# A change to a kernel

A Trainium2 kernel in Tile. Each change is traced through the code before it is run; then its result is given, and at the end why.

## The kernel

This version passes the check below. Parts that the changes do not touch are left out, as marked.

~~~python
import math
from contextlib import ExitStack, contextmanager
import concourse.bass as bass
import concourse.tile as tile
from concourse import bass_isa, mybir
from concourse.masks import make_identity
from concourse._compat import with_exitstack
F32 = mybir.dt.float32
BF16 = mybir.dt.bfloat16
F16 = mybir.dt.float16
F8 = mybir.dt.float8e4
I32 = mybir.dt.int32
I8 = mybir.dt.int8
I16 = mybir.dt.int16
U8 = mybir.dt.uint8
AF = mybir.ActivationFunctionType
ALU = mybir.AluOpType
AX = mybir.AxisListType
PSUM = bass.MemoryType.PSUM
DRAM = bass.MemoryType.DRAM
RMAX = bass_isa.ReduceOp.max
P = 128
N = 4096
NB = N // P
D = 64
G = 512
NG = N // G
GB = G // P
JT = 4
NQ = NB // JT
ALPHA = 0.2
LN_EPS = 1e-5
EXP_CAP = 87.0
# ... lines 34 to 50 left out
EDGES4 = 0x38383838
SHIFT_Z = 40.0
VAL = float(1 << 14)
LO = float(1 << 11)
DVE_STEP = 6
SPREAD = 18.0
# ... lines 57 to 78 left out
):
    nc = tc.nc
    NH, F, O = W_sp.shape[0] + W_int.shape[0], W_sp.shape[1], W_sp.shape[2]
    HS = W_sp.shape[0]
# ... lines 83 to 89 left out
    npool = ctx.enter_context(tc.tile_pool(name="nodes", bufs=1))
    spool = ctx.enter_context(tc.tile_pool(name="small", bufs=2))
    apool = ctx.enter_context(tc.tile_pool(name="adj", bufs=3))
    ident = cpool.tile([P, P], F32, name="ident")
    make_identity(nc, ident)
    ones = cpool.tile([P, P], F32, name="ones")
# ... lines 96 to 115 left out
    def over(col, width):
        return col.unsqueeze(2).to_broadcast([P, col.shape[1], width])
    def small(name, width=NB):
        return spool.tile([P, width], F32, name=name, tag=name)
    def layernorm_relu():
        with tc.tile_pool(name="ln", bufs=1) as wide:
            layernorm_relu_in(wide)
    def layernorm_relu_in(wide):
        mean = small("ln_mean")
# ... lines 125 to 131 left out
        nc.scalar.activation(var, var, AF.Sqrt, bias=eps_t, scale=1.0 / D)
# ... lines 133 to 136 left out
        ps = pool.tile([P, G], F32, name="tr", tag="misc")
# ... lines 138 to 141 left out
        ps = pool.tile([P, G], F32, name="row", tag="misc")
# ... lines 143 to 150 left out
        st = pool.tile([width, G], F32, name="sums", tag="sums", bufs=2)
        nc.scalar.copy(st, acc)
        ps = ps_pool.tile([P, GB, width], F32, name="sumsT", tag="misc")
# ... lines 154 to 174 left out
                pr = work.tile([P, G], F32, name="pr", tag="pr", bufs=4)
# ... lines 176 to 186 left out
        em = work.tile([P, GB, heads], F32, name="em", tag="em", bufs=2)
# ... lines 188 to 204 left out
        t = spool.tile([P, G], F32, name="srow", tag="srow")
        nc.vector.tensor_scalar(t, ps, cmax, EXP_CAP, ALU.add, ALU.min)
        nc.scalar.activation(dst, t, AF.Exp, scale=1.0 - ALPHA)
    with ExitStack() as l0:
        lp = l0.enter_context(tc.tile_pool(name="l0", bufs=1))
# ... lines 210 to 232 left out
            ps_acc = ha.enter_context(tc.tile_pool(name="ps_acc", bufs=6, space=PSUM))
# ... lines 234 to 282 left out
            pss = ps.tile([P, HO], F32, name="pss", tag="misc")
# ... lines 284 to 286 left out
            Y = hp.tile([P, NB, NH, O1], F32, name="Y")
# ... lines 288 to 326 left out
                    ps_acc.tile([P, G], F32, name=f"acc{k}", tag="acc") for k in range(NH // 2)
# ... lines 328 to 385 left out
            ps_acc = oa.enter_context(tc.tile_pool(name="ps_oacc", bufs=2, space=PSUM))
            ps = oa.enter_context(tc.tile_pool(name="ps_omisc", bufs=4, space=PSUM))
            wsum = spool.tile([P, D], F32, name="wsum")
# ... lines 389 to 391 left out
            pss = ps.tile([P, D], F32, name="psso", tag="misc")
# ... lines 393 to 416 left out
    with ExitStack() as l1:
        lp = l1.enter_context(tc.tile_pool(name="l1", bufs=1))
        wide = l1.enter_context(tc.tile_pool(name="l1wide", bufs=2))
        work = l1.enter_context(tc.tile_pool(name="l1work", bufs=3))
        ps_acc = l1.enter_context(tc.tile_pool(name="ps_vacc", bufs=2, space=PSUM))
        ps_dist = l1.enter_context(tc.tile_pool(name="ps_dist", bufs=2, space=PSUM))
        ps = l1.enter_context(tc.tile_pool(name="ps_l1", bufs=2, space=PSUM))
# ... lines 424 to 462 left out
        pc = lp.tile([P, NB], F32, name="pc")
# ... lines 464 to 472 left out
        nc.scalar.activation(la, zn, AF.Ln, bias=one_t, scale=1.0)
# ... lines 474 to 488 left out
        for dst, scale, fill in (
            (XA, 1.0, lambda t: (nc.vector.memset(t[:, :, D], 1.0),
                                 nc.vector.tensor_copy(t[:, :, D + 1], a))),
            (LDn, m2c, lambda t: (nc.vector.memset(t[:, :, D], 1.0),
                                  nc.vector.tensor_scalar(t[:, :, D + 1], a, c2, None, ALU.mult))),
            (LDs, -2.0, lambda t: (nc.vector.tensor_copy(t[:, :, D], a),
# ... lines 495 to 508 left out
        HT = 2
# ... lines 510 to 520 left out
                        dm = work.tile([P, HT, G], F32, name="dm", tag="dm")
                        dd = work.tile([P, HT, G], F32, name="dd", tag="dd")
# ... lines 523 to 526 left out
                            pn = ps_dist.tile([P, G], F32, name="pn", tag="pn")
                            nc.tensor.matmul(pn, lhsT=LDn[:, js], rhs=XA[:, gi], start=True, stop=True)
                            pd = ps_dist.tile([P, G], F32, name="pd", tag="pd")
# ... lines 530 to 606 left out
        lp = l2.enter_context(tc.tile_pool(name="l2", bufs=1))
        work = l2.enter_context(tc.tile_pool(name="l2work", bufs=2))
        ps_acc = l2.enter_context(tc.tile_pool(name="ps_nacc", bufs=2, space=PSUM))
        ps = l2.enter_context(tc.tile_pool(name="ps_l2", bufs=3, space=PSUM))
        w2 = lp.tile([2 * D, D], F32, name="w2")
# ... lines 612 to 637 left out
            pz = ps.tile([P, GB, D], F32, name="pz", tag="misc")
# ... lines 639 to 658 left out
    with ExitStack() as l3:
        lp = l3.enter_context(tc.tile_pool(name="l3", bufs=1))
        work = l3.enter_context(tc.tile_pool(name="l3work", bufs=3))
        ps_acc = l3.enter_context(tc.tile_pool(name="ps_sacc", bufs=2, space=PSUM))
        ps = l3.enter_context(tc.tile_pool(name="ps_l3", bufs=2, space=PSUM))
# ... lines 664 to 678 left out
        after = lp.tile([P, P], BF16, name="after")
# ... lines 680 to 696 left out
        for g in range(NG):
            acc = ps_acc.tile([D, G], F32, name="sacc", tag="sacc")
# ... lines 699 to 701 left out
                m = work.tile([P, JT, G], BF16, name="m3", tag="m3")
# ... lines 703 to 763 left out
):
    nc = tc.nc
    NH, F, O = W_sp.shape[0] + W_int.shape[0], W_sp.shape[1], W_sp.shape[2]
    HS = W_sp.shape[0]
# ... lines 768 to 771 left out
    HO = NH * O
    D1 = D + 1
    fpool = top.enter_context(tc.tile_pool(name="flag", bufs=1))
    again = fpool.tile([P, 1], I32, name="again")
    ctx = ExitStack()
    cpool = ctx.enter_context(tc.tile_pool(name="const", bufs=1))
    npool = ctx.enter_context(tc.tile_pool(name="nodes", bufs=1))
    spool = ctx.enter_context(tc.tile_pool(name="small", bufs=2))
    dram = ctx.enter_context(tc.tile_pool(name="scratch", bufs=1, space=DRAM))
    ident = cpool.tile([P, P], F32, name="ident")
    make_identity(nc, ident)
    ones = cpool.tile([P, P], F32, name="ones")
    nc.vector.memset(ones, 1.0)
    consts = cpool.tile([P, 8], F32, name="consts")
    const_names = []
    def const(value, name):
        t = consts[:, len(const_names) : len(const_names) + 1]
        const_names.append(name)
# ... lines 790 to 792 left out
    neg1_t = const(-1.0, "neg1_t")
    one_t = const(1.0, "one_t")
    xs_t = const(0.5 * XS * LN2, "xs_t")
    nxs_t = const(-0.5 * XS * LN2, "nxs_t")
    up_t = const(SHIFT_Z, "up_t")
    dn_t = const(-SHIFT_Z, "dn_t")
    x = npool.tile([P, NB, D], F32, name="x")
    halves = [slice(b, b + NB // 2) for b in range(0, NB, NB // 2)]
    def load_x(form="(b p) f -> p b f"):
        for bs in halves:
# ... lines 803 to 809 stand in the diff
            t,
            adjT[q * JT * P : (q + 1) * JT * P, g * G : (g + 1) * G].rearrange(
                "(t p) i -> p t i", p=P
            ),
        )
        return t
    def over(col, width):
        return col.unsqueeze(2).to_broadcast([P, col.shape[1], width])
    def count_odd(pool, c):
        raw = pool.tile([P, HW], F32, name="raw", tag="raw", bufs=2)
        nc.sync.dma_start(raw, adjT[c % NB * P : (c % NB + 1) * P, c // NB * HW : (c // NB + 1) * HW])
        nc.vector.scalar_tensor_tensor(
            raw, raw, 0.0, raw, ALU.is_gt, ALU.not_equal, accum_out=bad[:, c : c + 1]
        )
    todo = iter(range(2 * NB))
    def small(name, width=NB):
        return spool.tile([P, width], F32, name=name, tag=name)
    def layernorm_relu(pool=None, tag="wide"):
        with ExitStack() as ln:
            wide = pool or ln.enter_context(tc.tile_pool(name="ln", bufs=1))
            for bs in halves:
                nb = bs.stop - bs.start
                hb = h[:, bs]
                mean = small("ln_mean", nb)
                nc.vector.tensor_reduce(mean, x[:, bs], AX.X, ALU.add)
                nc.vector.tensor_scalar(mean, mean, 1.0 / D, None, ALU.mult)
                nc.vector.tensor_tensor(hb, x[:, bs], over(mean, D), ALU.subtract)
# ... lines 837 to 839 left out
                nc.vector.tensor_reduce(var, sq, AX.X, ALU.add)
                nc.scalar.activation(var, var, AF.Sqrt, bias=eps_t, scale=1.0 / D)
                nc.vector.reciprocal(var, var)
                nc.vector.tensor_tensor(hb, hb, over(var, D), ALU.mult)
                nc.vector.tensor_scalar(hb, hb, 0.0, None, ALU.max)
    def transpose_to(dst, src, cols, pool, engine_copy):
        ps = pool.tile([P, G], F32, name="tr", tag="misc")
        for b, s in enumerate(src):
            nc.tensor.transpose(ps[:cols, b * P : (b + 1) * P], s, ident)
        engine_copy(dst, ps[:cols, : len(src) * P])
    def row_of(cols, pool):
        ps = pool.tile([P, G], F32, name="row", tag="misc")
# ... lines 852 to 859 left out
        st = pool.tile([width, G], F32, name="sums", tag="sums", bufs=2)
        nc.scalar.copy(st, acc)
        ps = ps_pool.tile([P, GB, width], F32, name="sumsT", tag="misc")
# ... lines 863 to 873 left out
    with ExitStack() as l0:
        lp = l0.enter_context(tc.tile_pool(name="l0", bufs=1))
        who = lp.tile([P, NB, D + 2], F32, name="who")
# ... lines 877 to 894 left out
        def feature_loads(hp):
            FT_all = lp.tile([P, N], F32, name="FT")
            FT = FT_all[0:K0]
# ... lines 898 to 944 left out
        mask_d = [
            [dram.tile([P, JT, HW], U8, name=f"edges{q}_{hf}") for hf in range(2)]
            for q in range(NQ)
        ]
        ea = l0.enter_context(ExitStack())
        noedge_d = [
            [dram.tile([P, JT, HW], U8, name=f"noedge{q}_{hf}") for hf in range(2)]
            for q in range(NQ)
        ]
# ... lines 954 to 969 left out
        def split16(hi, lo, src, tmp):
            nc.scalar.copy(hi, src)
            nc.vector.tensor_tensor(tmp, src, hi, ALU.subtract)
            nc.scalar.activation(lo, tmp, AF.Copy, scale=LO)
        def splitb(parts, src, tmp):
            nc.scalar.copy(parts[0], src)
            nc.vector.tensor_tensor(tmp, src, parts[0], ALU.subtract)
            nc.scalar.copy(parts[1], tmp)
            nc.vector.tensor_tensor(parts[2], tmp, parts[1], ALU.subtract)
        def col_maxs(m, n, name):
            full = lp.tile([P, n], F32, name=name)
            nc.gpsimd.partition_all_reduce(full, m, P, RMAX)
            return full
        done_at = []
        @contextmanager
        def behind(*marks):
            with ExitStack() as e:
                for i in marks:
                    e.enter_context(tc.issue_after(i))
                yield
        @contextmanager
        def in_order():
            traced = nc.cur_bb.bb.instructions
            mark = traced[-1]
            yield
            start = next(k for k in reversed(range(len(traced))) if traced[k] is mark) + 1
            last = {}
            for i in traced[start:]:
                if i.engine in (nc.vector.engine, nc.scalar.engine, nc.tensor.engine):
                    if i.engine in last:
                        tc.add_manual_dep(
                            i,
                            last[i.engine].name,
                            mybir.DependencyInfo(
                                mybir.DependencyClass.NoSync, mybir.DependencyReason.DATA
                            ),
                            reason="in_order",
                        )
                    last[i.engine] = i
        def staggered(*streams):
            live, left = [], list(streams)
            while live or left:
                if left:
                    live.append(left.pop(0))
                live = [g for g in live if next(g, g) is not g]
        def split_edges(pool, srow, negs, edges, n, step=DVE_STEP, others=True, bufs=2):
            w = srow.shape[1]
            at = []
            st = pool.tile([P, 2, w], I8, name="st", tag="st", bufs=2)
            for i in range(2):
                if (n + i) % step == step - 1:
                    nc.vector.tensor_scalar(
                        st[:, i, :].bitcast(U8), srow, negs[:, i : i + 1], EDGE, ALU.is_gt, ALU.mult
                    )
                else:
                    at.append(
                        nc.scalar.activation(
                            st[:, i, :], srow, AF.Sign, bias=negs[:, i : i + 1], scale=-1.0
                        )
                    )
            B = pool.tile([P, 2, w], U8, name="B", tag="B", bufs=bufs)
            at.append(
                nc.vector.tensor_tensor(
                    B.bitcast(I32), st.bitcast(I32), edges.bitcast(I32), ALU.bitwise_and
                )
            )
            done_at[:] = [i.ins for i in at[-2:]]
            if not others:
                return B.bitcast(F8), None
            C = pool.tile([P, 2, w], U8, name="C", tag="C", bufs=2)
            nc.vector.tensor_tensor(C.bitcast(I32), B.bitcast(I32), edges.bitcast(I32), ALU.bitwise_xor)
            return B.bitcast(F8), C.bitcast(F8)
        MB = 4 * O
        fold_f = lp.tile([P, 4, NH], F32, name="fold_f")
        idq = ident.rearrange("p (q c h) -> p q c h", q=4, c=4)
# ... lines 1045 to 1055 left out
        fz = lp.tile([P, 2, NB, NH], F32, name="fz")
        fd = lp.tile([P, NB, NH, 6], BF16, name="fd")
        Z_d = dram.tile([NB // 4, P, (NH - 1) * 4 * O], F32, name="Z_d")
        vpool = ea.enter_context(tc.tile_pool(name="values", bufs=2))
# ... lines 1060 to 1105 left out
        with ExitStack() as pa:
            hp = pa.enter_context(tc.tile_pool(name="prep", bufs=1))
            work = pa.enter_context(tc.tile_pool(name="pwork", bufs=2))
            ps = pa.enter_context(tc.tile_pool(name="ps_prep", bufs=2, space=PSUM))
            ps2 = pa.enter_context(tc.tile_pool(name="ps_prep2", bufs=2, space=PSUM))
# ... lines 1111 to 1150 left out
            srow0 = vpool.tile([P, HW], F32, name="srow", tag="srow")
            now = value_tiles()
            with in_order():
# ... lines 1154 to 1167 left out
                tm = spool.tile([P, NH], F32, name="tm")
# ... lines 1169 to 1180 left out
                for g in range(HW // G):
                    pr = (ps, ps2)[g % 2].tile([P, G], F32, name="psr", tag="misc")
                    nc.tensor.matmul(
                        pr, lhsT=srep, rhs=FT[:, g * G : (g + 1) * G], start=True, stop=True
# ... lines 1185 to 1188 left out
                pzs = [work.tile([P, NB // 2, O], F32, name="pz", tag="pz") for _ in halves]
                fss = [work.tile([P, NB, NH], F32, name="fs", tag="fs") for _ in range(2)]
                staggered(
# ... lines 1192 to 1194 left out
                    value_part(0, *now, halves[0], z0[:, halves[0]], 1, z0[:, halves[0]]),
                )
                denominators(0, now[0])
                staggered(
                    value_part(0, *now, halves[1], z0[:, halves[1]], 0, pzs[1]),
                    value_part(0, *now, halves[1], z0[:, halves[1]], 1, z0[:, halves[1]]),
# ... lines 1201 to 1204 left out
                nc.scalar.activation(wn[:, :, 0:HS], wn[:, :, 0:HS], AF.Exp, scale=1.0 - ALPHA)
                nc.scalar.activation(
                    wn[:, :, HS:], wn[:, :, HS:], AF.Exp, scale=1.0 - ALPHA, bias=dn_t
                )
                sr = x_flat[:, 0 : 2 * G].rearrange("p (k i) -> p k i", k=2)
                for k in range(2):
                    pr = ps.tile([P, G], F32, name="prs", tag="misc")
                    for q in range(4):
                        g = k * 4 + q
                        nc.tensor.matmul(
                            pr[q * O : (q + 1) * O, :],
# ... lines 1216 to 1220 left out
                    nc.scalar.copy(sr[:, k, :], pr)
                pss = ps.tile([P, HO], F32, name="pss", tag="misc")
                nc.tensor.matmul(pss, lhsT=frep, rhs=rhq, start=True, stop=True)
                mean = work.tile([P, NH, O], F32, name="mean", bufs=1)
                nc.vector.tensor_scalar(
                    mean, pss.rearrange("p (h o) -> p h o", o=O), rows, None, ALU.mult
                )
                nc.scalar.copy(meanq[:, :, 0, :], mean)
                nc.vector.tensor_tensor(meanq[:, :, 1, :], mean, meanq[:, :, 0, :], ALU.subtract)
                tn = spool.tile([P, NH], F32, name="tn")
                nc.vector.tensor_reduce(tn, nt.rearrange("p b h -> p h b"), AX.X, ALU.max)
# ... lines 1232 to 1238 stand in the diff
                    sr[q * O : q * O + NH],
                )
        with ExitStack() as ha:
            hp = ha.enter_context(tc.tile_pool(name="heads", bufs=2))
            work = ha.enter_context(tc.tile_pool(name="hwork", bufs=1))
            ps_acc2 = ha.enter_context(tc.tile_pool(name="ps_acc2", bufs=1, space=PSUM))
            ps = ha.enter_context(tc.tile_pool(name="ps_misc", bufs=2, space=PSUM))
            ps_acc = ha.enter_context(tc.tile_pool(name="ps_acc", bufs=1, space=PSUM))
            def other_products(k):
                Z = (h, x)[k // 2 % 2].rearrange("p b d -> p (b d)").rearrange(
                    "p (s i) -> p s i", s=2
                )[:, k % 2, 0 : (NH - 1) * 4 * O]
                for b in range(0, 4, 2):
                    pw = ps.tile([P, 2, NH - 1, O], F32, name="pwh", tag="misc")
# ... lines 1253 to 1261 left out
                    (nc.vector.tensor_copy if b else nc.scalar.copy)(
# ... lines 1263 to 1269 left out
            pending = None
            for hf in range(2):
                if hf == 1:
                    mres = []
                    for q in range(NQ):
                        m = mpool.tile([P, JT, HW], U8, name="mres", tag="mres")
                        nc.sync.dma_start(m, mask_d[q][1])
                        mres.append(m)
                fme = work.tile([P, NH, HB], F32, name="fme", tag="fme")
                emh = work.tile([P, HB], F32, name="emh", tag="emh")
                em4 = work.tile([P, G], F16, name="em4", tag="em4")
                for hd in range(NH):
                    first = hd == 0
                    srow = srow0
                    if hf or hd:
                        srow = vpool.tile([P, HW], F32, name="srow", tag="srow")
# ... lines 1286 to 1314 left out
                    accB, accC = (
# ... lines 1316 to 1319 left out
                    parts = [(accB, yb[:, c]) for c in range(3)]
                    if spatial:
                        parts = [(a, yb[:, c].bitcast(F16)) for c, a in enumerate((accB, accL))]
                    parts.append((accD, yb[:, len(parts)]))
                    def add_up(acc, values, moving, start, stop):
                        for k in range(NS):
                            ins = nc.tensor.matmul(
# ... lines 1327 to 1333 left out
                    if first:
                        dm = ps.tile([P, G], F32, name="dm", tag="misc")
                    for j0 in range(0, NB, 2):
                        q = j0 // JT
                        t0 = j0 % JT
                        if spatial:
                            whole = j0 // 2 % 3 > 0
                        else:
                            whole = j0 // 2 % (5 if hf else 2) == 1
                        edges = mres[q][:, t0 : t0 + 2, :]
# ... lines 1344 to 1438 left out
                    ev = by_g
# ... lines 1440 to 1446 left out
                    def finish_unit(hf=hf, hd=hd, ev=ev, fme=fme):
                        wh = wn[:, hf * HB : (hf + 1) * HB, hd]
                        num = x.rearrange("p b d -> p (b d)").rearrange("p (b c) -> p b c", b=HB)
                        nm = work.tile([P, HB, O], F32, name="nm", tag="nm")
                        rd = work.tile([P, HB], F32, name="rd", tag="rd", bufs=2)
# ... lines 1452 to 1480 left out
                        nc.vector.tensor_tensor(
                            nm, nm, rd.unsqueeze(2).to_broadcast([P, HB, O]), ALU.mult
                        )
                        ng = by_g[:, 3].rearrange("p (b o) -> p b o", o=O)
                        nc.scalar.activation(ng, nm, AF.Relu, scale=-1.0)
                        nc.scalar.activation(ng, ng, AF.Exp, scale=-1.0)
                        nc.vector.scalar_tensor_tensor(
                            num[:, :, (hd % 4) * O : (hd % 4 + 1) * O], ng, -1.0, nm, ALU.add, ALU.max
# ... lines 1489 to 1492 left out
                        for bq in range(NS):
                            hT = by_g[:, 3]
                            transpose_to(
                                hT, [num[:, bq * GB + b, :] for b in range(GB)], P, ps, nc.scalar.copy
                            )
                            pw = ps.tile([P, GB, D + 2], F32, name="pwho", tag="misc")
# ... lines 1499 to 1506 left out
                            ws = who[:, hf * HB + bq * GB : hf * HB + (bq + 1) * GB, :]
                            if c == 0:
                                nc.vector.tensor_copy(ws, pw)
                            else:
                                nc.vector.tensor_tensor(ws, ws, pw, ALU.add)
                    pending = finish_unit
            pending()
        ea.close()
        load_x()
        HO2 = N // 4
        NK = HO2 // G
        OB = HO2 // P
# ... lines 1519 to 1730 stand in the diff
    KA = D + 2
    def scalar_tile(name):
        return lp.tile([P, 1], F32, name=name)
    rt, rabs, sqc, cc = (scalar_tile(n) for n in ("rt", "rabs", "sqc", "cc"))
    nc.gpsimd.dma_start(rt, r_in.unsqueeze(0).to_broadcast([P, 1]))
    nc.vector.scalar_tensor_tensor(rabs, rt, -1.0, rt, ALU.mult, ALU.max)
    nc.vector.reciprocal(sqc, rabs)
    nc.vector.tensor_tensor(cc, rt, rt, ALU.mult)
    nc.vector.reciprocal(cc, cc)
    c2, m2c, cneg, lnr, bz, be, maxn, hrow = (
# ... lines 1741 to 1757 left out
    def dot(wide, pool, a, b, name):
# ... lines 1759 to 1761 left out
        nc.vector.tensor_reduce(s, t, AX.X, ALU.add)
# ... lines 1763 to 1768 left out
    with tc.tile_pool(name="l1wide", bufs=2) as wide:
        a = dot(wide, lp, h, h, "a")
        pc = lp.tile([P, NB], F32, name="pc")
# ... lines 1772 to 1780 left out
        nc.scalar.activation(la, zn, AF.Ln, bias=one_t, scale=1.0)
# ... lines 1782 to 1820 left out
    def pairs_fast(es, VQ):
# ... lines 1822 to 1834 left out
        with ExitStack() as ss:
            wide = ss.enter_context(tc.tile_pool(name="pfwide", bufs=2))
# ... lines 1837 to 1937 left out
            def factors(batch):
                tc.keep_in_program_order(
                    nc.scalar.preload_act_table_set("natural_log_exp_and_others")
                )
                for job in batch:
                    act(tiles[job][1], tiles[job][1], AF.Ln, scale=2.0**-XS)
                for job in batch:
                    at, xt = tiles[job]
                    root = work.tile([P, GB, G], F32, name="root", tag="root", bufs=1)
                    act(root, xt, AF.Exp, scale=0.5, bias=xs_t)
                    nc.vector.tensor_tensor(at, at, root, ALU.add)
                    act(xt, xt, AF.Exp, scale=-0.5, bias=nxs_t)
                for job in batch:
                    at, xt = tiles[job]
                    act(at, at, AF.Ln, bias=one_t, scale=1.0)
                    nc.vector.scalar_tensor_tensor(at, at, TMAX, xt, ALU.min, ALU.mult)
# ... lines 1954 to 2380 left out
~~~

## The check

Each version is built for the chip and then run in the instruction-level simulator with its race detector on. The run must end, and the outputs must be finite and agree with the reference within bounds. A version can fail by a data race, a semaphore race, a deadlock, NaN or inf, wrong values, a read of memory that it has not written, or a refusal by the build. The simulator fills memory that was never written with NaN and refuses most reads of bytes that still belong to an earlier tile. Tile gives a tile its slot at its first write; tiles of one tag take their slots in the order in which the code first writes them, while other ready work may be reordered; a deadlock over slots is found when the kernel is built.

## Change 1, to the kernel above

~~~diff
--- before.py
+++ after.py
@@ -803,7 +803,7 @@
             nc.sync.dma_start(x[:, bs], x_in.rearrange(form, p=P)[:, bs])
     load_x("(p b) f -> p b f")
     h = npool.tile([P, NB, D], F32, name="h")
-    bad = npool.tile([P, 2 * NB + 1], F32, name="bad")
+    bad = npool.tile([P, 2 * NB + 2], F32, name="bad")
     def load_adj(apool, g, q):
         t = apool.tile([P, JT, G], F32, name="adj", tag="adj")
         nc.sync.dma_start(
@@ -1232,7 +1232,7 @@
                 tn = col_maxs(tn, NH, "tmin")
                 nc.vector.tensor_tensor(tn, tn, cm[:, 0, :], ALU.add)
                 nc.vector.tensor_scalar(tn, tn, SPREAD, None, ALU.is_gt)
-                nc.vector.tensor_reduce(bad[:, 2 * NB :], tn[:, 0:HS], AX.X, ALU.max)
+                nc.vector.tensor_reduce(bad[:, 2 * NB : 2 * NB + 1], tn[:, 0:HS], AX.X, ALU.max)
             for q in range(4):
                 nc.sync.dma_start(
                     srow_d.rearrange("h (k q i) -> h q k i", k=2, q=4)[:, q],
@@ -1519,212 +1519,242 @@
         with ExitStack() as ob:
             hp = ob.enter_context(tc.tile_pool(name="outatt", bufs=1))
             work = ob.enter_context(tc.tile_pool(name="owork", bufs=2))
-            ps_acc = ob.enter_context(tc.tile_pool(name="ps_oacc", bufs=7, space=PSUM))
-            ps = ob.enter_context(tc.tile_pool(name="ps_omisc", bufs=1, space=PSUM))
-            tm = spool.tile([P, 1], F32, name="otm")
-            nc.vector.tensor_reduce(tm, who[:, :, D + 1], AX.X, ALU.max)
-            omax = col_maxs(tm, 1, "omax")
-            pr = ps.tile([NB, P], F32, name="pro", tag="misc")
-            nc.tensor.transpose(pr, who[:, :, D], ident)
+            ps_acc = ob.enter_context(tc.tile_pool(name="ps_oacc", bufs=6, space=PSUM))
+            ps = ob.enter_context(tc.tile_pool(name="ps_omisc", bufs=2, space=PSUM))
+            vals = who[:, :, 0:D]
+            tcol = who[:, :, D + 1]
+            nto = hp.tile([P, NB], F32, name="nto")
+            wno = hp.tile([P, NB], F32, name="wno")
+            td = hp.tile([P, NB], F32, name="td")
+            fz = hp.tile([P, 2, NB], F32, name="fzo")
+            Qo = hp.tile([P, 1], F32, name="Qo")
             ro = hp.tile([NB, P], F32, name="ro")
-            nc.scalar.copy(ro, pr)
+            srow = hp.tile([P, N], F32, name="srowo")
             orow_d = dram.tile([1, N], F32, name="orow_d")
-            nc.sync.dma_start(orow_d.rearrange("o (b p) -> (o b) p", b=NB), ro)
-            srow = hp.tile([P, N], F32, name="srowo")
-            nc.sync.dma_start(srow, orow_d.to_broadcast([P, N]))
-            nto = hp.tile([P, NB], F32, name="nto")
-            nc.vector.tensor_scalar(nto, who[:, :, D + 1], -1.0, None, ALU.mult)
-            wno = hp.tile([P, NB], F32, name="wno")
-            nc.vector.tensor_scalar(wno, who[:, :, D], omax, EXP_CAP, ALU.add, ALU.min)
-            nc.scalar.activation(wno, wno, AF.Exp, scale=1.0 - ALPHA, bias=dn_t)
-            td = hp.tile([P, NB], F32, name="td")
-            nc.vector.tensor_scalar(td, who[:, :, D + 1], omax, None, ALU.subtract)
-            fz = hp.tile([P, 2, NB], F32, name="fzo")
-            nc.scalar.activation(fz[:, 0], td, AF.Exp, bias=up_t)
-            nc.scalar.activation(fz[:, 1], td, AF.Exp, scale=ALPHA)
-            MO = 3 * D + 6
-            YB = hp.tile([P, NB, MO], BF16, name="YBo")
+            YB = hp.tile([P, NB, 2, D], F16, name="YBo")
             YC = hp.tile([P, NB, 2, D], F16, name="YCo")
-            YDo = hp.tile([P, NB, O], BF16, name="YDo")
-            nc.vector.memset(YDo, 0.0)
-            for i in range(2):
-                fs = work.tile([P, NB], F32, name="fso", tag="fso")
-                nc.vector.tensor_scalar(fs, fz[:, i], VAL, None, ALU.mult)
-                splitb([YB[:, :, 3 * D + 3 * i + c] for c in range(3)], fs, fs)
-            nc.vector.tensor_copy(YDo[:, :, 0:3], YB[:, :, 3 * D + 3 :])
-            mm = spool.tile([P, 2], F32, name="mm")
-            nc.vector.tensor_reduce(mm[:, 0:1], who[:, :, 0:D], AX.XY, ALU.max)
-            nc.vector.tensor_reduce(mm[:, 1:2], who[:, :, 0:D], AX.XY, ALU.min)
-            nc.vector.tensor_scalar(mm[:, 1:2], mm[:, 1:2], -1.0, None, ALU.mult)
-            m1 = spool.tile([P, 1], F32, name="m1")
-            nc.vector.tensor_reduce(m1, mm, AX.X, ALU.max)
-            Mo = col_maxs(m1, 1, "Mo")
-            nc.vector.tensor_scalar(Mo, Mo, 1e-30, None, ALU.max)
-            Qo = hp.tile([P, 1], F32, name="Qo")
-            nc.vector.reciprocal(Qo, Mo)
-            nc.vector.tensor_scalar(Qo, Qo, VAL, None, ALU.mult)
-            wsum = spool.tile([P, D], F32, name="wsum")
-            nc.vector.tensor_reduce(
-                wsum, who[:, :, 0:D].rearrange("p b d -> p d b"), AX.X, ALU.add
-            )
-            pss = ps.tile([P, D], F32, name="psso", tag="misc")
-            nc.tensor.matmul(pss, lhsT=ones, rhs=wsum, start=True, stop=True)
-            mean = hp.tile([P, D], F32, name="omean")
-            nc.vector.tensor_scalar(mean, pss, Qo, 1.0 / N, ALU.mult, ALU.mult)
-            mhl = hp.tile([P, 2, D], F16, name="mhlo")
-            split16(mhl[:, 0], mhl[:, 1], mean, mean)
+            YD1 = hp.tile([P, NB, O], BF16, name="YD1")
+            YD2 = hp.tile([P, NB, O], BF16, name="YD2")
+            nc.gpsimd.memset(YD1, 0.0)
+            nc.gpsimd.memset(YD2, 0.0)
             meano = hp.tile([P, NK, 2, D], F16, name="meano")
-            nc.vector.memset(meano, 0.0)
-            for k in range(NK):
-                nc.scalar.copy(meano[k * O : k * O + 1, k], mhl[k * O : k * O + 1])
-            OG = 8
-            for b0 in range(0, NB, OG):
-                bs = slice(b0, b0 + OG)
-                for i in range(2):
-                    fq = work.tile([P, OG], F32, name="fq", tag="fq")
-                    nc.vector.tensor_scalar(fq, fz[:, i, bs], Qo, None, ALU.mult)
-                    pz = work.tile([P, OG, D], F32, name="pzo", tag="pzo")
-                    nc.vector.tensor_tensor(pz, who[:, bs, 0:D], over(fq, D), ALU.mult)
-                    if i == 0:
-                        splitb([YB[:, bs, c * D : (c + 1) * D] for c in range(3)], pz, pz)
-                    else:
-                        split16(YC[:, bs, 0, :], YC[:, bs, 1, :], pz, pz)
-            M1 = MO - P
             fold_1 = hp.tile([P, D], F32, name="fold_1")
             nc.vector.tensor_tensor(fold_1, ident[:, 0:D], ident[:, D:], ALU.add)
-            fold_2 = hp.tile([P, D + 2], F32, name="fold_2")
-            nc.vector.tensor_copy(fold_2[:, 0:D], ident[:, 0:D])
-            for i in range(2):
-                nc.vector.tensor_reduce(
-                    fold_2[:, D + i : D + i + 1],
-                    ident[:, D + 3 * i : D + 3 * i + 3],
-                    AX.X,
-                    ALU.add,
-                )
             fold_3 = hp.tile([P, D], F32, name="fold_3")
             nc.vector.scalar_tensor_tensor(
                 fold_3, ident[:, D:], 1.0 / LO, ident[:, 0:D], ALU.mult, ALU.add
             )
-            fold_4 = hp.tile([P, 4], F32, name="fold_4")
-            nc.vector.tensor_reduce(
-                fold_4, ident.rearrange("p (q c) -> p q c", q=4)[:, :, 0:3], AX.X, ALU.add
-            )
-            for u in range(4):
-                us = slice(u * HO2, (u + 1) * HO2)
-                hs = slice((u % 2) * HO2, (u % 2 + 1) * HO2)
-                acc1, acc2, accC = (
-                    [ps_acc.tile([P, G], F32, name="acco", tag="acc") for _ in range(NK)]
-                    for _ in range(3)
-                )
-                dm = ps_acc.tile([P, G], F32, name="dmo", tag="acc")
-                for q in range(NQ):
-                    if q % 2 == 0:
-                        count_odd(work, next(todo))
-                    m = work.tile([P, JT, HO2], U8, name="mo", tag="mo", bufs=3)
-                    nc.sync.dma_start(m, mask_d[q][u // 2][:, :, hs])
-                    nm = work.tile([P, JT, HO2], U8, name="nmo8", tag="nmo8")
+            fold_4 = hp.tile([P, 3, NK], F32, name="fold_4")
+            idq = ident.rearrange("p (q c) -> p q c", q=4)
+            for i in range(2):
+                nc.vector.tensor_reduce(
+                    fold_4[:, i], idq[:, 0:NK, 3 * i : 3 * i + 3], AX.X, ALU.add
+                )
+            nc.vector.tensor_reduce(fold_4[:, 2], idq[:, NK:, 0:3], AX.X, ALU.add)
+            mx = spool.tile([P, 2, 4], F32, name="mx")
+            m3 = spool.tile([P, 4], F32, name="m3")
+            for i, bs in enumerate(halves):
+                nc.vector.tensor_reduce(mx[:, i, 0:1], tcol[:, bs], AX.X, ALU.max)
+                nc.vector.tensor_reduce(mx[:, i, 1:2], tcol[:, bs], AX.X, ALU.min)
+                nc.vector.tensor_reduce(mx[:, i, 2:3], vals[:, bs], AX.XY, ALU.max)
+                nc.vector.tensor_reduce(mx[:, i, 3:4], vals[:, bs], AX.XY, ALU.min)
+            with in_order():
+                pr = ps.tile([NB, P], F32, name="pro", tag="misc")
+                nc.tensor.transpose(pr, who[:, :, D], ident)
+                nc.scalar.copy(ro, pr)
+                nc.sync.dma_start(orow_d.rearrange("o (b p) -> (o b) p", b=NB), ro)
+                for u in range(4):
+                    us = slice(u * HO2, (u + 1) * HO2)
+                    nc.sync.dma_start(srow[:, us], orow_d[:, us].to_broadcast([P, HO2]))
+                for i in range(2):
                     nc.vector.tensor_scalar(
-                        nm.bitcast(I32), m.bitcast(I32), EDGES4, None, ALU.bitwise_xor
-                    )
-                    nc.gpsimd.dma_start(noedge_d[q][u // 2][:, :, hs], nm)
-                    for t in range(JT):
-                        j = q * JT + t
-                        fl = dict(start=(j == 0), stop=(j == NB - 1))
-                        if t % 2 == 0:
-                            Bs, Cs = split_edges(
-                                work, srow[:, us], nto[:, j : j + 2], m[:, t : t + 2, :], j
-                            )
-                        B, C = Bs[:, t % 2], Cs[:, t % 2]
-                        for k in range(NK):
-                            ks = slice(k * G, (k + 1) * G)
-                            nc.tensor.matmul(acc1[k], lhsT=YB[:, j, 0:P], rhs=B[:, ks], **fl)
-                            nc.tensor.matmul(acc2[k][0:M1, :], lhsT=YB[:, j, P:], rhs=B[:, ks], **fl)
-                            nc.tensor.matmul(
-                                accC[k],
-                                lhsT=YC[:, j].rearrange("p s d -> p (s d)"),
-                                rhs=C[:, ks],
-                                start=(j == 0),
-                                stop=False,
-                            )
-                    for t in range(JT):
-                        j = q * JT + t
-                        for k in range(NK):
-                            nc.tensor.matmul(
-                                dm[k * O : (k + 1) * O, :],
-                                lhsT=YDo[:, j, :],
-                                rhs=m[:, t, k * G : (k + 1) * G].bitcast(F8),
-                                start=(j == 0),
-                                stop=(j == NB - 1),
-                            )
-                DM = NK * O
-                dsum = work.tile([P, G], F32, name="dsumo", tag="dsumo")
-                nc.vector.tensor_copy(dsum[0:DM], dm[0:DM])
-                em4 = work.tile([P, G], F16, name="em4o", tag="em4o")
-                nc.vector.tensor_scalar(em4[0:DM], dsum[0:DM], 0.0, None, ALU.is_equal)
-                for k in range(NK):
-                    nc.tensor.matmul(
-                        accC[k],
-                        lhsT=meano[0:DM, k].rearrange("p s d -> p (s d)"),
-                        rhs=em4[0:DM],
-                        start=False,
-                        stop=True,
-                    )
-                pd = ps.tile([P, GB, NK], F32, name="pdo", tag="misc")
+                        mx[:, i, 1::2], mx[:, i, 1::2], -1.0, None, ALU.mult
+                    )
+                nc.vector.tensor_tensor(m3, mx[:, 0], mx[:, 1], ALU.max)
+                m3 = col_maxs(m3, 4, "omax")
+                Mo = lp.tile([P, 1], F32, name="Mo")
+                nc.vector.tensor_scalar(nto, tcol, -1.0, None, ALU.mult)
+                nc.vector.tensor_scalar(td, tcol, m3[:, 0:1], None, ALU.subtract)
+                nc.scalar.activation(fz[:, 0], td, AF.Exp)
+                nc.scalar.activation(fz[:, 1], td, AF.Exp, scale=ALPHA)
+                nc.vector.tensor_tensor(Mo, m3[:, 2:3], m3[:, 3:4], ALU.max)
+                nc.vector.tensor_scalar(Mo, Mo, 1e-30, None, ALU.max)
+                nc.vector.reciprocal(Qo, Mo)
+                nc.vector.tensor_scalar(Qo, Qo, VAL, None, ALU.mult)
+                def parts(g, i):
+                    bs = slice(g * NB // 4, (g + 1) * NB // 4)
+                    fq = work.tile([P, NB // 4], F32, name="fq", tag="fq")
+                    nc.vector.tensor_scalar(fq, fz[:, i, bs], Qo, None, ALU.mult)
+                    pz = work.tile([P, NB // 4, D], F32, name="pzo", tag="pzo")
+                    nc.vector.tensor_tensor(pz, vals[:, bs], over(fq, D), ALU.mult)
+                    yield 1
+                    y = (YB, YC)[i]
+                    nc.scalar.copy(y[:, bs, 0], pz)
+                    yield 1
+                    nc.vector.tensor_tensor(y[:, bs, 1] if i else pz, pz, y[:, bs, 0], ALU.subtract)
+                    yield 1
+                    if i == 0:
+                        nc.scalar.activation(y[:, bs, 1], pz, AF.Copy, scale=LO)
+                        yield 1
+                def factors(i):
+                    fs = work.tile([P, NB], F32, name="fso", tag="fso")
+                    nc.vector.tensor_scalar(fs, fz[:, i], VAL, None, ALU.mult)
+                    yield 1
+                    p3 = [YD1[:, :, 3 * i + c] for c in range(3)]
+                    for c in range(2):
+                        nc.scalar.copy(p3[c], fs)
+                        yield 1
+                        nc.vector.tensor_tensor(fs if c == 0 else p3[2], fs, p3[c], ALU.subtract)
+                        yield 1
+                staggered(parts(0, 0), parts(0, 1), factors(0), factors(1))
+                nc.vector.tensor_copy(YD2[:, :, 0:3], YD1[:, :, 3:6])
+                for g in range(1, 4):
+                    staggered(parts(g, 0), parts(g, 1))
+                nc.vector.tensor_scalar(
+                    wno, who[:, :, D], m3[:, 0:1], EXP_CAP, ALU.add, ALU.min
+                )
+                nc.scalar.activation(wno, wno, AF.Exp, scale=1.0 - ALPHA)
+                wsum = spool.tile([P, D], F32, name="wsum")
+                nc.vector.tensor_reduce(wsum, vals.rearrange("p b d -> p d b"), AX.X, ALU.add)
+                pss = ps.tile([P, D], F32, name="psso", tag="misc")
+                nc.tensor.matmul(pss, lhsT=ones, rhs=wsum, start=True, stop=True)
+                mean = hp.tile([P, NK, D], F32, name="omean")
+                nc.vector.tensor_scalar(mean[:, 0], pss, Qo, 1.0 / N, ALU.mult, ALU.mult)
+                for k in reversed(range(NK)):
+                    r = (NK + k) * O
+                    nc.vector.tensor_scalar(
+                        mean[:, k], mean[:, 0], ident[:, r : r + 1], None, ALU.mult
+                    )
+                nc.scalar.copy(meano[:, :, 0, :], mean)
+                nc.vector.tensor_tensor(
+                    meano[:, :, 1, :], mean, meano[:, :, 0, :], ALU.subtract
+                )
+                sp = spool.tile([P, 1], F32, name="spo")
+                nc.vector.tensor_tensor(sp, m3[:, 0:1], m3[:, 1:2], ALU.add)
+                nc.vector.tensor_scalar(bad[:, 2 * NB + 1 :], sp, SPREAD, None, ALU.is_gt)
+            def finish_unit(u, evs):
+                evD, evB, evC = evs[0], evs[1 : 1 + NK], evs[1 + NK :]
+                w2 = wno[:, u * OB : (u + 1) * OB].rearrange("p (k b) -> p b k", k=NK)
+                pd = ps.tile([P, GB, 3, NK], F32, name="pdo", tag="misc")
                 for b in range(GB):
                     nc.tensor.matmul(
-                        pd[:, b],
-                        lhsT=dsum[0:DM, b * P : (b + 1) * P],
-                        rhs=fold_4[0:DM, 0:NK],
+                        pd[:, b].rearrange("p i k -> p (i k)"),
+                        lhsT=evD[:, b * P : (b + 1) * P],
+                        rhs=fold_4.rearrange("p i k -> p (i k)"),
                         start=True,
                         stop=True,
                     )
-                fmo = work.tile([P, NK, GB], F32, name="fmo", tag="fmo")
-                nc.vector.tensor_copy(fmo.rearrange("p k b -> p b k"), pd)
-                w2 = wno[:, u * OB : (u + 1) * OB]
-                rd = work.tile([P, NK, GB], F32, name="rdo", tag="rdo")
-                nc.vector.tensor_scalar(rd, fmo, 0.0, VAL, ALU.is_equal, ALU.mult)
-                nc.vector.tensor_tensor(rd, rd, fmo, ALU.add)
-                evs = []
-                for i, acc in enumerate(acc1 + acc2 + accC):
-                    ev = work.tile([P, G], F32, name="evo", tag="evo", bufs=6)
-                    r = M1 if i // NK == 1 else P
-                    (nc.vector.tensor_copy if i % 2 else nc.scalar.copy)(ev[0:r], acc[0:r])
-                    evs.append(ev)
+                rd = work.tile([P, GB, NK], F32, name="rdo", tag="rdo")
+                dk = work.tile([P, GB, NK], F32, name="dko", tag="dko")
+                nc.vector.tensor_scalar(rd, pd[:, :, 2], 0.0, VAL, ALU.is_equal, ALU.mult)
+                nc.vector.tensor_tensor(rd, rd, pd[:, :, 2], ALU.add)
+                nc.vector.tensor_tensor(dk, pd[:, :, 0], w2, ALU.mult)
+                nc.vector.tensor_tensor(dk, dk, pd[:, :, 1], ALU.subtract)
+                nc.vector.tensor_tensor(dk, dk, rd, ALU.add)
+                nc.vector.tensor_scalar(dk, dk, 1e-30, None, ALU.max)
+                nc.vector.reciprocal(dk, dk)
+                nc.vector.tensor_scalar(dk, dk, Mo, None, ALU.mult)
                 for k in range(NK):
                     nm = work.tile([P, GB, D], F32, name="nmo", tag="nmo")
-                    pn = ps.tile([P, GB, D + 2], F32, name="pno", tag="misc")
-                    for b in range(GB):
-                        bs = slice(b * P, (b + 1) * P)
-                        nc.tensor.matmul(
-                            pn[:, b, :], lhsT=evs[NK + k][0:M1, bs], rhs=fold_2[0:M1], start=True, stop=False
-                        )
-                        nc.tensor.matmul(
-                            pn[:, b, 0:D], lhsT=evs[k][:, bs], rhs=fold_1, start=False, stop=True
-                        )
-                    wk = w2[:, k * GB : (k + 1) * GB]
-                    nc.vector.tensor_tensor(nm, pn[:, :, 0:D], over(wk, D), ALU.mult)
-                    dk = work.tile([P, GB], F32, name="dko", tag="dko")
-                    nc.vector.tensor_tensor(dk, pn[:, :, D], wk, ALU.mult)
-                    nc.vector.tensor_tensor(dk, dk, pn[:, :, D + 1], ALU.subtract)
-                    nc.vector.tensor_tensor(dk, dk, rd[:, k, :], ALU.add)
-                    nc.vector.tensor_scalar(dk, dk, 1e-30, None, ALU.max)
-                    nc.vector.reciprocal(dk, dk)
-                    nc.vector.tensor_scalar(dk, dk, Mo, None, ALU.mult)
-                    pc = ps.tile([P, GB, D], F32, name="pco", tag="misc")
-                    for b in range(GB):
-                        nc.tensor.matmul(
-                            pc[:, b, :],
-                            lhsT=evs[2 * NK + k][:, b * P : (b + 1) * P],
-                            rhs=fold_3,
-                            start=True,
-                            stop=True,
-                        )
-                    nc.vector.tensor_tensor(nm, nm, pc, ALU.add)
-                    nc.vector.tensor_tensor(nm, nm, over(dk, D), ALU.mult)
+                    for ev, fold, first in ((evB[k], fold_3, True), (evC[k], fold_1, False)):
+                        pn = ps.tile([P, GB, D], F32, name="pno", tag="misc")
+                        for b in range(GB):
+                            nc.tensor.matmul(
+                                pn[:, b, :],
+                                lhsT=ev[:, b * P : (b + 1) * P],
+                                rhs=fold,
+                                start=True,
+                                stop=True,
+                            )
+                        if first:
+                            nc.vector.tensor_tensor(nm, pn, over(w2[:, :, k], D), ALU.mult)
+                        else:
+                            nc.vector.tensor_tensor(nm, nm, pn, ALU.add)
+                    nc.vector.tensor_tensor(nm, nm, over(dk[:, :, k], D), ALU.mult)
                     nc.scalar.activation(nm, nm, AF.Tanh)
                     b0 = u * OB + k * GB
                     xg = x[:, b0 : b0 + GB, :]
                     nc.vector.tensor_tensor(xg, xg, nm, ALU.add)
+            pending = None
+            for u in range(4):
+                us = slice(u * HO2, (u + 1) * HO2)
+                hs = slice((u % 2) * HO2, (u % 2 + 1) * HO2)
+                accB, accC = (
+                    [ps_acc.tile([P, G], F32, name="acco", tag="acc") for _ in range(NK)]
+                    for _ in range(2)
+                )
+                dd = ps_acc.tile([P, G], F32, name="ddo", tag="acc")
+                for q in range(NQ):
+                    if q % 4 == 0:
+                        count_odd(work, next(todo))
+                    m = work.tile([P, JT, HO2], U8, name="mo", tag="mo", bufs=3)
+                    nc.sync.dma_start(m, mask_d[q][u // 2][:, :, hs])
+                    nm8 = work.tile([P, JT, HO2], U8, name="nmo8", tag="nmo8")
+                    nc.vector.tensor_scalar(
+                        nm8.bitcast(I32), m.bitcast(I32), EDGES4, None, ALU.bitwise_xor
+                    )
+                    nc.gpsimd.dma_start(noedge_d[q][u // 2][:, :, hs], nm8)
+                    B2 = []
+                    for t in range(0, JT, 2):
+                        j0 = q * JT + t
+                        B, C = split_edges(
+                            work, srow[:, us], nto[:, j0 : j0 + 2], m[:, t : t + 2, :], j0, NB + 1, True, 4
+                        )
+                        B2.append(B)
+                        for acc, Y, E in ((accB, YB, B), (accC, YC, C)):
+                            for i in range(2):
+                                j = j0 + i
+                                for k in range(NK):
+                                    sums = nc.tensor.matmul(
+                                        acc[k],
+                                        lhsT=Y[:, j].rearrange("p s d -> p (s d)"),
+                                        rhs=E[:, i, k * G : (k + 1) * G],
+                                        start=j == 0,
+                                        stop=acc is accB and j == NB - 1,
+                                    )
+                    with behind(sums.ins):
+                        for t in range(JT):
+                            j = q * JT + t
+                            fl = dict(start=(j == 0), stop=(j == NB - 1))
+                            for k in range(NK):
+                                ks = slice(k * G, (k + 1) * G)
+                                nc.tensor.matmul(
+                                    dd[k * O : (k + 1) * O, :],
+                                    lhsT=YD1[:, j],
+                                    rhs=B2[t // 2][:, t % 2, ks],
+                                    **fl,
+                                )
+                                nc.tensor.matmul(
+                                    dd[(NK + k) * O : (NK + k + 1) * O, :],
+                                    lhsT=YD2[:, j],
+                                    rhs=m[:, t, ks].bitcast(F8),
+                                    **fl,
+                                )
+                    if q == 0 and pending:
+                        finish_unit(*pending)
+                        pending = None
+                evD = work.tile([P, G], F32, name="evD", tag="evD", bufs=1)
+                nc.vector.tensor_copy(evD, dd)
+                em = work.tile([P, G], F16, name="emo", tag="emo", bufs=1)
+                nc.vector.tensor_scalar(em, evD, 0.0, None, ALU.is_equal)
+                evs = [evD]
+                for k in range(NK):
+                    ev = work.tile([P, G], F32, name="evB", tag="evB", bufs=NK)
+                    (nc.vector.tensor_copy if k else nc.scalar.copy)(ev, accB[k])
+                    evs.append(ev)
+                for k in range(NK):
+                    nc.tensor.matmul(
+                        accC[k],
+                        lhsT=meano[NK * O :, k].rearrange("p s d -> p (s d)"),
+                        rhs=em[NK * O :],
+                        start=False,
+                        stop=True,
+                    )
+                    ev = work.tile([P, G], F32, name="evC", tag="evC", bufs=NK)
+                    (nc.vector.tensor_copy if k else nc.scalar.copy)(ev, accC[k])
+                    evs.append(ev)
+                pending = (u, evs)
+            finish_unit(*pending)
     layernorm_relu()
     l1 = ctx.enter_context(ExitStack())
     lp = l1.enter_context(tc.tile_pool(name="l1", bufs=1))
~~~

### Trace

1. The diff, hunk by hunk.
- Hunk 1: `bad` grows to 66 columns.
- Hunk 2: the spread flag is written to column 64 only.
- Hunk 3: the output attention is rewritten. `ps_oacc` goes 7→6 banks and `ps_omisc` 1→2. `YB` becomes F16 hi/lo. `YD1`, `YD2` and `dd` are new, `fold_4` is [P,3,NK], and `finish_unit` is deferred by one unit. `count_odd` runs at `q % 4` in place of `q % 2`. Column 65 of `bad` gets a flag.

2. Constants. NB=32, NQ=8, HO2=1024, NK=2, OB=8, GB=4. O is not printed. `fold_4` views `ident` as q=4 blocks of 32, and `evD` is contracted over all 128 partitions against it, with `dd` rows up to `(NK+k+1)*O` = 4·O. That gives O=32, which matches `pr[q * O : (q + 1) * O, :]` for q<4.

3. `count_odd` and `bad`. `todo = iter(range(2 * NB))` holds 64 jobs, and job c writes `bad[:, c : c + 1]` through `accum_out`.
- Old loop: `q % 2 == 0` gives q=0,2,4,6 over 4 units, 16 calls.
- New loop: `q % 4 == 0` gives q=0,4 over 4 units, 8 calls.
- The diff ends at line 1730 and adds no other call, so the printed code consumes 8 fewer jobs.
- Does anything take the 8 left over? If the other call sites have fixed counts, they take 48, the total becomes 56, and columns 56..63 are never written. No printed line clears `bad`. It exists to be reduced into the flag `again`, so that read would meet unwritten bytes.
- The other consumers of `todo` and the reader of `bad` are in the left-out lines; a loop draining `todo` there cannot be seen.
- On the printed lines, the writers of `bad` fall short by 8 columns.

4. Column 65. It is written by `nc.vector.tensor_scalar(bad[:, 2 * NB + 1 :], sp, SPREAD, None, ALU.is_gt)`. Column 64 is written by hunk 2, one column wide as before. `sp` is max t plus max(−t), from `m3[:, 0:1]` and `m3[:, 1:2]`. Both new slices have a writer.

5. `mx` and `m3`. For each half, all four columns of `mx[:, i]` are written. `mx[:, i, 1::2]` negates the two minima. `m3` is written, then rebound to the `col_maxs` tile "omax" from `lp`. `Mo` = max(col 2, col 3) is the largest magnitude, as before. `partition_all_reduce` runs on GpSimd with SBUF operands only.

6. PSUM space and slots. 6+2 = 8 banks. Each unit takes accB×2, accC×2 and dd, 5 tiles of tag "acc" in 6 slots.
- Unit 1's first accB takes the spare slot. The others wait for unit 0's tiles.
- Those are released by the `evD`, `evB` and `evC` copies. For unit 1 these copies need the evD (bufs=1), evB and evC (bufs=2) slots, which unit 0's `finish_unit` frees.
- That call is traced at q=0 of unit 1, before unit 1's copies. It needs "misc", "rdo", "dko" and "nmo" slots, `wno`, `Mo` and `x`, and none of these wait on unit 1.
- Inside `finish_unit`, `pd` is last read by `dk - pd[:, :, 1]`, which needs no `pn`. The two `pn` tiles per k cycle through 2 slots. No cycle forms.

7. B slots. `split_edges(..., j0, NB + 1, True, 4)` sets step=33, others=True, bufs=4. `(n + i) % 33 == 32` needs j=32, but j ≤ 31, so every sign goes to ScalarE. Each q makes two B tiles, both held until the `dd` matmuls of that q, and 4 slots cover two q. `m` (bufs=3) is held the same way. The `behind(sums.ins)` edge points at an earlier TensorE instruction.

8. Accumulation in `dd`. The four groups occupy partitions 0-31, 32-63, 64-95 and 96-127, one quadrant each, with `start` at j=0. The Trainium skill, "PSUM — Partial Sum Buffer", states that the first matmul clears bits only in the quadrants it writes, so the groups stay independent. All 128 rows are written before `tensor_copy(evD, dd)`. All four use K=128, so they are column tiles. `pd[:, b]` and `pn[:, b, :]` are single start-and-stop matmuls into disjoint columns, so nothing accumulates there.

9. Closing matmul into `accC[k]`. `lhsT=meano[64:, k]` and `rhs=em[64:]` both start at partition 64 with K=64, and the output is 128 rows. It is a half-height row tile following full-height writes to the same bank. The full-height writes occupy its rows too, and the two banks k=0,1 are separate. The same Trainium skill page warns about different row tiles of one tiling mode; only one 64-row tile writes each bank here.

10. `meano`. `mean[:, 0]` is written from `pss`. With k reversed, k=1 reads `mean[:, 0]` times `ident[:, 96]`, then k=0 scales in place by `ident[:, 64]`. Row 64 is `dd` block 2 (k=0) and row 96 is block 3 (k=1), where `YD2` column 0 sums over `m`. `em` is 1 on the zero-padded rows, but `meano` is zero there. Hi and lo are written over all partitions, lo unscaled, matching `fold_1` for C.

11. Folds.
- `YB` lo is scaled by LO and paired with `fold_3` (1/LO). `YC` lo is unscaled and paired with `fold_1`.
- `YD1` columns 0-2 hold exp(td)·VAL in three bf16 parts, columns 3-5 hold exp(α·td)·VAL. `YD2` columns 0-2 copy the latter after `factors(1)` has finished in `staggered`.
- `fold_4[:, 0]` picks rows 32k+0..2, `[:, 1]` rows 32k+3..5, and `[:, 2]` rows 64+32k+0..2.
- So dk = pd0·w − pd1 + rd, as in the old formula. `w2` as "p b k" matches `pd[:, :, i]`, and `w2[:, :, k]` is block u·8+k·4+b.
- The SHIFT_Z biases are dropped from both `fz[:, 0]` and `wno`, so they cancel. `pz` ≤ VAL = 16384 fits F16, and lo·2048 ≤ 8·2048 fits too. Wide spreads are left to the flag in column 65.

12. Slots in `staggered`. `fq` and `pzo` have 2 slots for two streams per g, and `fso` has 2 for two streams. Each g finishes tracing before the next begins, so `in_order` never places a slot's writer ahead of its releaser. `srow` is loaded in four quarters after the `orow_d` store, a dependency Tile tracks. `YB` shrinks from 198 bf16 columns to 128, which offsets `YD2` and the two extra B slots.

13. Weighing. Steps 4 to 12 close on printed lines: slots, banks, writers and arithmetic hold. The open item is step 3: eight `count_odd` calls that write `bad` are removed and no such call is added. If the remaining call sites are fixed in number, columns 56..63 stay unwritten on every schedule, and the flag's reduce reads memory never written. A draining loop in the omitted lines would undo this and give a pass. The forecast follows the printed shortfall: an unwritten read, with NaN as the second form.

Verdict before the run: it reads memory that it has not written, or goes out of bounds (chance of passing: 45 in 100).

### Result

The version read memory that it had not written, or went out of bounds.

~~~text
RuntimeError: Attempt to read data for sbuf tensor bad_89 (id: 12) accessed memory that's partially uninitialized
~~~

## Trying a fix

Step 3 found it. The message's tensor `bad_89` is `bad`. The rewritten loop's `q % 4 == 0` makes 8 calls of `count_odd` where 16 stood, so 8 columns likely lack a writer. The repair restores that cadence, since every column needs its own edge check rather than a fill.

~~~diff
--- before.py
+++ after.py
@@ -1686,5 +1686,5 @@
                 dd = ps_acc.tile([P, G], F32, name="ddo", tag="acc")
                 for q in range(NQ):
-                    if q % 4 == 0:
+                    if q % 2 == 0:
                         count_odd(work, next(todo))
                     m = work.tile([P, JT, HO2], U8, name="mo", tag="mo", bufs=3)
~~~

With q = 0, 2, 4, 6 in each of four units, the loop again takes 16 jobs from `todo`, the count under which the earlier version wrote every column. Columns 64 and 65 keep their own writers. The tag `raw` keeps its two slots, so the space total is unchanged. The remaining risk is a fault after the reader of `bad`, or wrong values in the rewritten attention that the first error hid. Chance of passing: 87 in 100.

The patched version passed the check.

The run confirms that calling `count_odd` at `q % 2 == 0` removes the unwritten read, and the rest of change 1 passes with it; the patched version was not run on a chip. It cures the fault: the columns get real counts. It gives up only the change's sparser `count_odd` cadence. That 8 columns lacked a writer was marked likely, since the other call sites are in left-out lines.

## Why change 1 failed

The rule comes from the code: `todo = iter(range(2 * NB))` holds 64 jobs, and in the printed lines job c alone writes its column, through `accum_out` in `count_odd`; every one of these 64 columns that is later read needs its job to have run, unless a left-out line writes it. Before the change, four calls in each of four units kept the printed loop's share of the jobs at 16.

On a chip the read would return stale SBUF bytes, and the chunks of `adjT` whose jobs did not run would go unchecked for odd entries; what that does to the outputs depends on the left-out reader.

The trace in hindsight. The forecast before the first run was right, and step 3 decided it: its counts of 16 and 8 calls and of 64 jobs recompute. One side remark of step 12 does not recount: `YB` going from 198 to 128 two-byte columns over 32 blocks saves 4480 bytes per partition, while `YD2` (2048, with O=32) and two extra B slots (2 × 2048) add 6144, so that saving alone does not offset them; this had no part in the failure. Step 3 rested on left-out lines for the other call sites and for the reader of `bad`; its 48, 56 and "columns 56..63" are inferred, and the message confirms only that `bad` is partly unwritten. The failing run settles step 13's doubt: nothing wrote all of `bad` before the read. The trace named no second fault, and the patched version showed none.

To carry over. When a change alters how often a loop calls `next()` on a fixed job list whose jobs each write one column of a tile, recount the calls against the list's length and the columns that are later read.
